# A change to a kernel

A Trainium2 kernel in raw Bass. Each change is traced through the code before it is run; then its result is given, and at the end why.

## The inputs

From the reference program:

~~~python
kernel_name = 'mk_sandwich_d2_jaxref_r8_50a198'
~~~

The reference program's inputs, by name, type and shape:

~~~text
L0_attn_x: float32 [16, 256, 128]
L0_attn_Wq: float32 [128, 128]
L0_attn_Wk: float32 [128, 128]
L0_attn_Wv: float32 [128, 128]
L0_attn_Wo: float32 [128, 128]
L0_ffn_wqkv: float32 [2, 128, 1536]
L0_ffn_q_scale: float32 [2, 64]
L0_ffn_k_scale: float32 [2, 64]
L0_ffn_wo: float32 [2, 512, 128]
L0_ffn_ln_g: float32 [2, 128]
L0_ffn_ln_b: float32 [2, 128]
L0_ffn_w1: float32 [2, 128, 682]
L0_ffn_b1: float32 [2, 682]
L0_ffn_w2: float32 [2, 341, 128]
L0_ffn_b2: float32 [2, 128]
L1_attn_W_in: float32 [128, 512]
L1_attn_conv_w: float32 [256, 4]
L1_attn_conv_b: float32 [256]
L1_attn_W_x: float32 [256, 96]
L1_attn_W_dt: float32 [64, 256]
L1_attn_b_dt: float32 [256]
L1_attn_A_log: float32 [256, 16]
L1_attn_D: float32 [256]
L1_attn_W_out: float32 [256, 128]
L1_ffn_w_gate: int32 [384, 128]
L1_ffn_w_up: int32 [384, 128]
L1_ffn_w_down: int32 [128, 384]
~~~

## The kernel

This version passes the check below. Parts that the changes do not touch are left out, as marked.

~~~python
import numpy as np
from contextlib import ExitStack, contextmanager
import concourse.bass as bass
from concourse import mybir
F32 = mybir.dt.float32
I32 = mybir.dt.int32
F32R = mybir.dt.float32r
ALU = mybir.AluOpType
ACT = mybir.ActivationFunctionType
AX = mybir.AxisListType
P = 128
BATCH, SEQ, DIM = 16, 256, 128
TPB = SEQ // P
NT = BATCH * TPB
LN_EPS = 1e-5
LEN_SCALE = 2.0 ** 8
AH, ADK = 16, 8
AG = 4
DEPTH, FH, FD, WIN = 2, 8, 64, 64
INNER = FH * FD
HID = DIM * 4 * 2 // 3
HCH = [(0, 114), (114, 114), (228, 113)]
MASKED = 1e30
DIN, NST, DTR, NCONV = 256, 16, 64, 4
CH = DIN // P
HID1 = 384
def shape_constants():
# ... lines 28 to 36 left out
    cosr, sinr = np.tile(cos, (AH, 1)), np.tile(sin * sign, (AH, 1))
# ... lines 38 to 71 left out
def flat(ap):
    return ap.rearrange("p a c -> p (a c)")
def build(nc, d, out, stop=99):
    ctx = ExitStack()
    names = {}
    def sb(name, shape, dt=F32):
        return ctx.enter_context(nc.sbuf_tensor(name, shape, dt))
    stage_semaphores = []
    def sem(name):
        stage_semaphores[-1].append(nc.alloc_semaphore(name=name))
        return stage_semaphores[-1][-1]
    @contextmanager
    def stage():
        stage_semaphores.append([])
        yield
        nc.clear_and_free_semaphores(stage_semaphores.pop())
        nc.all_engine_barrier()
    with ctx:
        X = sb("X", [P, NT, DIM])
        Z = sb("Z", [P, NT, DIM])
        Y = sb("Y", [P, NT, DIM])
        STAT = sb("STAT", [P, NT, 6])
        RSTD = sb("RSTD", [P, NT])
        NMR = sb("NMR", [P, NT])
        EPS = sb("EPS", [P, 2])
        ident = sb("ident", [P, P])
        ps = ctx.enter_context(nc.psum_tensor("ps", [P, 8, 512], F32))
        xv = d["x"].rearrange("b (t p) d -> p (b t) d", p=P)
        ov = out.rearrange("b (t p) d -> p (b t) d", p=P)
        x_in = nc.alloc_semaphore(name="x_in")
        passed = {}
        def wait_alone(e, semaphore, value):
            if e.engine not in passed:
                passed[e.engine] = nc.alloc_semaphore(name=f"passed_{len(passed)}")
            e.wait_ge(semaphore, value)
            e.sem_inc(passed[e.engine], 1)
# ... lines 108 to 110 left out
            def _(e):
                e.dma_start(X[:, :, :], xv).then_inc(x_in, 16)
                e.wait_ge(x_in, 16)
            @block.gpsimd
            def _(e):
                e.memset(ident[:, :], 0.0).then_inc(ident_zero, 1)
                e.memset(EPS[:, 0:1], LN_EPS)
                e.memset(EPS[:, 1:2], 1e-24)
                e.wait_ge(ident_zero, 1)
                e.affine_select(out=ident[:, :], in_=ident[:, :], compare_op=ALU.not_equal, fill=1.0,
                                base=0, pattern=[[-1, P]], channel_multiplier=1).then_inc(ident_made, 1)
        def norm_stats(tag, src, count):
# ... lines 123 to 125 left out
            with nc.Block() as block:
                @block.vector
                def _(e):
                    if count:
                        with e.Fori(0, NT // 4) as i:
                            for t in range(4):
                                e.bn_stats(STAT[:, bass.ds(i * 4 + t, 1), :].rearrange("p a c -> p (a c)"),
                                           src[:, bass.ds(i * 4 + t, 1), :].rearrange("p a c -> p (a c)")).then_inc(s_link, 1)
                        e.wait_ge(s_link, NT)
                    base = NT if count else 0
                    e.tensor_tensor(tmp, STAT[:, :, 1], STAT[:, :, 4], ALU.subtract).then_inc(s_link, 1)
# ... lines 137 to 145 left out
                def _(e):
                    e.preload_act_table_set("natural_log_exp_and_others")
                    e.wait_ge(s_sum, 1)
                    e.activation(sq, tmp, ACT.Ln, scale=1.0 / DIM, bias=EPS[:, 0:1]).then_inc(s_rstd, 1)
                    e.wait_ge(s_rstd, 1)
                    e.activation(RSTD[:, :], sq, ACT.Exp, scale=-0.5).then_inc(s_rstd, 1)
# ... lines 152 to 157 left out
                def _(e):
                    with e.Fori(0, NT // 4) as i:
                        for t in range(4):
                            k = bass.ds(i * 4 + t, 1)
                            e.activation(Z[:, k, :].rearrange("p a c -> p (a c)"), Z[:, k, :].rearrange("p a c -> p (a c)"),
                                         ACT.Identity, scale=RSTD[:, k], bias=NMR[:, k]).then_inc(s_t, 1)
                @block.vector
                def _(e):
                    with e.Fori(0, NT // 4) as i:
                        e.wait_ge(s_t, i * 4 + 4)
                        k = bass.ds(i * 4, 4)
                        e.tensor_tensor(X[:, k, :], X[:, k, :], Z[:, k, :], ALU.add).then_inc(s_x, 1)
        def store():
            s_out = sem("stored")
            with nc.Block() as block:
                @block.sync
                def _(e):
                    e.dma_start(ov, X[:, :, :]).then_inc(s_out, 16)
                    e.wait_ge(s_out, 16)
        def attention():
            with ExitStack() as c:
                def tb(name, shape, dt=F32):
                    return c.enter_context(nc.sbuf_tensor(name, shape, dt))
                W = tb("a_w", [P, 6, P])
# ... lines 182 to 189 left out
                QK = tb("a_qk", [P, 2, SEQ])
                QKh, QKl = tb("a_qk_high", [P, 2, SEQ], F32R), tb("a_qk_low", [P, 2, SEQ], F32R)
                QKX = tb("a_qkx", [P, 2, 4, 2, SEQ], F32R)
                VM = tb("a_VM", [P, 2, TPB, AG, AG, 32])
                NSB = NPT = 4
                SBS = tb("a_scores", [P, NSB, 2, SEQ])
                PR = tb("a_probs", [P, NSB, 2, SEQ])
                PT = tb("a_probsT", [P, NPT, 2, TPB, P])
                MN = tb("a_min", [P, 2, 32])
                RS = tb("a_rsum", [P, SEQ])
                OT = tb("a_oT", [P, SEQ])
# ... lines 201 to 203 left out
                S = {n: sem("a_" + n) for n in names}
                pairs = [(qt, r, sp) for qt in range(TPB) for r in range(AG) for sp in range(2)]
                NPAIR, NQUAD = len(pairs), len(pairs) // 2
                SBANK, TBANK, OBANK, XBANK = 0, 2, 4, 6
                def past(e, semaphore, value):
                    if not (isinstance(value, int) and value <= 0):
                        e.wait_ge(semaphore, value)
                def sequences(prepare, attend, finish):
                    def both(i, u, before, ahead):
                        for step in range(NPAIR):
                            attend(i, u, step, before)
                            if ahead is not None:
                                prepare(ahead, 1 - u, step)
                    for step in range(NPAIR):
                        prepare(0, 0, step)
                    both(0, 0, None, 1)
                    return both
                def run(e, prepare, attend, finish):
                    both = sequences(prepare, attend, finish)
                    with e.Fori(0, BATCH // 2 - 1) as k:
                        both(2 * k + 1, 1, 2 * k, 2 * k + 2)
                        both(2 * k + 2, 0, 2 * k + 1, 2 * k + 3)
                    both(BATCH - 1, 1, BATCH - 2, None)
                    for step in range(NPAIR):
                        finish(BATCH - 1, 1, step)
                with nc.Block() as block:
                    @block.sync
                    def _(e):
                        for n, name in enumerate(["wq", "wqr", "wk", "wkr", "wv", "wo0"]):
                            e.dma_start(W[:, n, :], d[name]).then_inc(S["w_in"], 16)
                        e.dma_start(rope[:, :, :], d["rope"]).then_inc(S["w_in"], 16)
                        e.dma_start(dist[:, :, :], d["dist"]).then_inc(S["w_in"], 16)
                        e.dma_start(onesm[:, :, :], d["onesmask"]).then_inc(S["w_in"], 16)
                        e.dma_start(copies_in[:, :, :, :], d["copies"]).then_inc(S["w_in"], 16)
                        e.wait_ge(S["w_in"], 160)
                    @block.gpsimd
                    def _(e):
                        e.memset(VM[:, :, :, :, :, :], 0.0).then_inc(S["vm_zero"], 1)
                        def halves(i):
                            past(e, S["low_ready"], i)
                            past(e, S["x_psum"], i * 4)
                            for n, s in enumerate(("rot_q", "rot_k")):
                                e.wait_ge(S[s], i + 1)
                                e.tensor_tensor(QK[:, n, :], rot[:, n, 0, :], rot[:, n, 1, :], ALU.add).then_inc(S["qk_ready"], 1)
                            e.wait_ge(S["high_ready"], i + 1)
                            e.tensor_tensor(QKl[:, :, :].rearrange("p a t -> p (a t)"), QK[:, :, :].rearrange("p a t -> p (a t)"),
                                            QKh[:, :, :].bitcast(F32).rearrange("p a t -> p (a t)"), ALU.subtract).then_inc(S["low_ready"], 1)
# ... lines 251 to 254 left out
                    def _(e):
                        e.wait_ge(S["vm_zero"], 1)
                        def prepare(i, u, step):
# ... lines 258 to 271 left out
                            if step == 7:
                                e.wait_ge(S["qk_ready"], i * 2 + 2)
                                past(e, S["x_psum"], i * 4)
                                e.activation(QKh[:, :, :], QK[:, :, :], ACT.Copy).then_inc(S["high_ready"], 1)
                            if step in (10, 12, 14, 15):
# ... lines 277 to 279 left out
                                e.activation(QKX[:, u, s, :, :].rearrange("p a t -> p (a t)"), ps[:, XBANK + s % 2, :], ACT.Copy)\
                                 .then_inc(S["x_ready"], 1)
                        def evac(i, p):
                            if p % 2:
                                e.wait_ge(S["pT_psum"], i * NPAIR + p + 1)
                                past(e, S["pv_done"], i * NQUAD + p // 2 - 1)
                                e.activation(PT[:, p % NPT, :, :, :].rearrange("p a b c -> p (a b c)"), ps[:, TBANK + p % 2, :],
                                             ACT.Copy).then_inc(S["pT_odd"], 1)
                        def finish(i, u, step):
                            if step < 2:
                                evac(i, NPAIR - 2 + step)
                            if step == 10:
                                wait_alone(e, S["z_psum"], i + 1)
                                e.activation(flat(Z[:, bass.ds(i * TPB, TPB), :]), ps[:, OBANK + u, 0:SEQ], ACT.Copy)\
                                 .then_inc(S["z_ready"], 1)
                        def attend(i, u, p, before):
                            past(e, S["pT_psum"], i * NPAIR + p - NSB + 1)
                            for a in range(2):
                                e.wait_ge(S["s_moved"], i * 2 * NPAIR + 2 * p + a + 1)
                                e.activation(PR[:, p % NSB, a, :], SBS[:, p % NSB, a, :], ACT.Exp, scale=-1.0,
                                             bias=MN[:, u, 2 * p + a:2 * p + a + 1]).then_inc(S["p_ready"], 1)
                            if p >= 2:
                                evac(i, p - 2)
                            if before is not None:
                                finish(before, 1 - u, p)
                        run(e, prepare, attend, finish)
                    @block.vector
                    def _(e):
                        e.wait_ge(S["w_in"], 160)
                        e.tensor_copy(copies[:, :, :, :], copies_in[:, :, :, :]).then_inc(S["copies_ready"], 1)
                        def prepare(i, u, step):
                            if step == 1:
                                e.wait_ge(S["xT_psum"], i + 1)
                                past(e, S["v_psum"], i)
                                e.tensor_copy(xT[:, :], ps[:, XBANK, 0:SEQ]).then_inc(S["xT_ready"], 1)
                            for at, n, ready, psum in ((3, 0, "rot_q", "q_psum"), (4, 1, "rot_k", "k_psum")):
                                if step == at:
                                    e.wait_ge(S[psum], i + 1)
                                    past(e, S["qk_ready"], i * 2)
                                    e.tensor_tensor(rot[:, n, :, :].rearrange("p a t -> p (a t)"), ps[:, XBANK + 1 - n, :],
                                                    rope[:, 2 * n:2 * n + 2, :].rearrange("p a t -> p (a t)"), ALU.mult).then_inc(S[ready], 1)
                        def evac(i, p):
                            if p % 2 == 0:
                                e.wait_ge(S["pT_psum"], i * NPAIR + p + 1)
                                past(e, S["pv_done"], i * NQUAD + p // 2 - 1)
                                e.tensor_copy(PT[:, p % NPT, :, :, :].rearrange("p a b c -> p (a b c)"), ps[:, TBANK + p % 2, :])\
                                 .then_inc(S["pT_even"], 1)
                        def finish(i, u, step):
                            if step < 2:
                                evac(i, NPAIR - 2 + step)
                            if step == 5:
                                e.wait_ge(S["pv_done"], (i + 1) * NQUAD)
                                e.reciprocal(RS[:, :], ps[:, OBANK + u, SEQ:2 * SEQ]).then_inc(S["rs_ready"], 1)
                                e.wait_ge(S["rs_ready"], i + 1)
# ... lines 334 to 340 left out
                        def attend(i, u, p, before):
                            qt, r, sp = pairs[p]
                            if not (isinstance(i, int) and i == 0 and p < NSB):
                                wait_alone(e, S["p_ready"], i * 2 * NPAIR + 2 * (p - NSB) + 2)
                            wait_alone(e, S["s_psum"], i * NPAIR + p + 1)
# ... lines 346 to 350 left out
                            if p >= 2:
                                evac(i, p - 2)
                            if before is not None:
                                finish(before, 1 - u, p)
                        run(e, prepare, attend, finish)
                    @block.tensor
                    def _(e):
                        e.wait_ge(S["w_in"], 160)
                        e.wait_ge(S["copies_ready"], 1)
                        def prepare(i, u, step):
# ... lines 361 to 380 left out
                            if step in (8, 10, 12, 14):
# ... lines 382 to 393 left out
                                ins.then_inc(S["x_psum"], 1)
                        def turn(i, p):
                            if p % 2:
                                past(e, S["pT_odd"], i * NQUAD + p // 2)
                            else:
                                past(e, S["pT_even"], i * NQUAD + p // 2)
                            e.wait_ge(S["p_ready"], i * 2 * NPAIR + 2 * p + 2)
                            for a in range(2):
                                for kb in range(TPB):
                                    at = (a * TPB + kb) * P
                                    ins = e.transpose(ps[:, TBANK + p % 2, at:at + P], PR[:, p % NSB, a, kb * P:(kb + 1) * P], ident[:, :])
                            ins.then_inc(S["pT_psum"], 1)
                        def weigh(i, u, k):
                            qt, r, _ = pairs[2 * k]
                            e.wait_ge(S["pT_even"], i * NQUAD + k + 1)
# ... lines 409 to 412 left out
                            for kb in range(TPB):
                                for what in range(2):
                                    for g in range(AG):
# ... lines 416 to 418 left out
                                        ins = e.matmul(ps[o, OBANK + u, at:at + P], w, PT[:, (2 * k + g // 2) % NPT, g % 2, kb, :],
                                                       start=(k == 0 and kb == 0 and what == 0), stop=(k == NQUAD - 1 and kb == TPB - 1),
                                                       skip_group_check=True)
                            ins.then_inc(S["pv_done"], 1)
                        def finish(i, u, step):
                            if step < 2:
                                turn(i, NPAIR - 2 + step)
                            if step in (1, 3):
                                weigh(i, u, NQUAD - 2 + step // 2)
                            if step == 9:
                                e.wait_ge(S["oT_ready"], i + 1)
                                for t in range(TPB):
                                    ins = e.matmul(ps[:, OBANK + u, t * P:(t + 1) * P], OT[:, t * P:(t + 1) * P], W[:, 5, :], start=True, stop=True)
                                ins.then_inc(S["z_psum"], 1)
                        def attend(i, u, p, before):
# ... lines 434 to 442 left out
                            if p >= 2:
                                turn(i, p - 2)
                            if p >= 5 and p % 2:
                                weigh(i, u, (p - 5) // 2)
                            if before is not None:
                                finish(before, 1 - u, p)
                        run(e, prepare, attend, finish)
        def make_y():
            y_made = sem("y_made")
            with nc.Block() as block:
                @block.scalar
                def _(e):
                    with e.Fori(0, NT // 4) as i:
                        for t in range(4):
                            k = bass.ds(i * 4 + t, 1)
                            e.activation(flat(Y[:, k, :]), flat(X[:, k, :]), ACT.Identity, scale=RSTD[:, k],
                                         bias=NMR[:, k]).then_inc(y_made, 1)
        def window_attention(l):
            c = ExitStack()
            with c:
                def tb(name, shape, dt=F32):
                    return c.enter_context(nc.sbuf_tensor(name + str(l), shape, dt))
                NC = INNER // P
# ... lines 466 to 469 left out
                SQ = tb("w_sq", [P, 2 * INNER])
                SS, RN = tb("w_ss", [P, 2, 2 * FH]), tb("w_rn", [P, 2, 2 * FH])
                QK = tb("w_qk", [P, 2 * INNER])
                RC, RSN = tb("w_rc", [P, 2 * INNER]), tb("w_rs", [P, 2, 2 * INNER])
                V = tb("w_v", [P, 4, INNER])
                QT, KT = tb("w_qT", [P, 2, NC, P]), tb("w_kT", [P, 2, NC, SEQ])
                SBS, PR = tb("w_scores", [P, 4, 2, 192]), tb("w_probs", [P, 4, 2, SEQ])
                PT = tb("w_probsT", [P, 4, 2, TPB, P])
                MN, SM = tb("w_min", [P, 4, 4, 2]), tb("w_sum", [P, 4, 4, 2])
                OT = tb("w_oT", [P, 2, NC, P])
                names = ("w_in zeroed tables yg_ready yT_psum hT_ready qk_psum v_psum sq_ready sum_ready ss_ready ln_ready rn_ready "
                         "v_ready qk_ready rs_ready rc_ready r_ready rT_psum rT_ready s_psum s_moved p_ready ri_ready n_ready pT_psum "
                         "pT_even pT_odd pv_done oT_ready o_psum y_ready").split()
                S = {n: sem(f"w{l}_{n}") for n in names}
                KEYS = [P, 192]
                SBANK, TBANK, OBANK, QBANK, YBANK, VBANK = 0, 2, 4, 5, 6, 7
                STEPS = 4
                def heads(s):
                    return [4 * (s // 2) + 2 * x + s % 2 for x in range(2)]
                def past(e, semaphore, value, alone=False):
                    if not (isinstance(value, int) and value <= 0):
                        (wait_alone if alone else lambda e, s, v: e.wait_ge(s, v))(e, semaphore, value)
                def run(e, step):
                    def steps(T, m):
                        for s in range(STEPS):
                            def pair(lag, f):
                                back, sp = divmod(s - lag, STEPS)
                                if not isinstance(T, int) or 0 <= T + back < NT:
                                    f(T + back, (m + back) % 4, sp)
                            def prep(at, f):
                                if (s - at) % STEPS == 0:
                                    ahead = 2 + (s - at) // STEPS
                                    if not isinstance(T, int) or 0 <= T + ahead < NT:
                                        f(T + ahead, (m + ahead) % 4)
                            step(pair, prep)
                    for T in range(-3, 4):
                        steps(T, T % 4)
                    with e.Fori(1, NT // 4 - 1) as k:
                        for m in range(4):
                            steps(4 * k + m, m)
                    for T in range(NT - 4, NT + 3):
                        steps(T, T % 4)
                with nc.Block() as block:
                    @block.sync
                    def _(e):
                        e.dma_start(wqkv[:, :], d["wqkv"][l]).then_inc(S["w_in"], 16)
                        e.dma_start(wo[:, :, :], d["wo"][l].rearrange("(c p) n -> p c n", p=P)).then_inc(S["w_in"], 16)
                        e.dma_start(xpos[:, :, :, :], d["xpos"]).then_inc(S["w_in"], 16)
                        e.dma_start(wmask[:, :, :], d["wmask"]).then_inc(S["w_in"], 16)
                        for n, name in enumerate(("qs", "ks")):
                            row = d[name][l:l + 1, :]
                            e.dma_start(scl[:, 2 * n, :], row.to_broadcast([P, FD])).then_inc(S["w_in"], 16)
                            for x in range(2):
# ... lines 523 to 527 left out
                    def _(e):
# ... lines 529 to 534 left out
                        def sines(T, m, n):
                            past(e, S["rT_psum"], 2 * (T - 1))
                            e.wait_ge(S["qk_ready"], 2 * T + n + 1)
                            src = QK[:, n * INNER:(n + 1) * INNER].rearrange("p (h x c) -> p h x c", h=FH, x=2)
                            dst = RSN[:, m % 2, n * INNER:(n + 1) * INNER].rearrange("p (h x c) -> p h x c", h=FH, x=2)
                            tab = xpos[:, m % TPB, 2 * n + 1, :].rearrange("p (x c) -> p x c", x=2)
                            for x in range(2):
                                e.tensor_tensor(dst[:, :, x, :], src[:, :, 1 - x, :],
                                                tab[:, x, :].unsqueeze(1).to_broadcast([P, FH, FD // 2]), ALU.mult)\
                                 .then_inc(S["rs_ready"], 1)
                        def divide(T, m, s):
                            t = m % TPB
                            n, to = KEYS[t], 0 if t == 0 else WIN
                            wait_alone(e, S["ri_ready"], T * STEPS + s + 1)
                            for x in range(2):
                                pr = PR[:, s, x, to:to + n]
                                e.tensor_scalar(pr, pr, SM[:, m, s, x:x + 1], 1.0, ALU.mult, ALU.mult).then_inc(S["n_ready"], 1)
                        def step(pair, prep):
                            pair(2, divide)
                            prep(4, lambda T, m: sines(T, m, 0))
                            prep(5, lambda T, m: sines(T, m, 1))
                        run(e, step)
                    @block.scalar
                    def _(e):
                        e.preload_act_table_set("natural_log_exp_and_others")
                        e.wait_ge(S["zeroed"], 2)
                        def stream(T, m):
                            past(e, S["yT_psum"], T - 1, alone=True)
                            e.activation(yg[:, m % 2, :], flat(Y[:, bass.ds(T, 1), :]), ACT.Copy).then_inc(S["yg_ready"], 1)
                        def squares(T, m):
                            past(e, S["ss_ready"], T)
                            for n in range(2):
                                e.wait_ge(S["qk_psum"], 2 * T + n + 1)
                                e.activation(SQ[:, n * INNER:(n + 1) * INNER], ps[:, QBANK + n, :], ACT.Square).then_inc(S["sq_ready"], 1)
                        def roots(T, m):
                            rn = RN[:, m % 2, :]
                            e.wait_ge(S["ss_ready"], T + 1)
                            e.activation(rn, SS[:, m % 2, :], ACT.Ln, scale=LEN_SCALE ** 2).then_inc(S["ln_ready"], 1)
                            e.wait_ge(S["ln_ready"], T + 1)
                            e.activation(rn, rn, ACT.Exp, scale=-0.5).then_inc(S["rn_ready"], 1)
                        def values(T, m):
                            e.wait_ge(S["v_psum"], T + 1)
                            e.activation(V[:, m, :], ps[:, VBANK, :], ACT.Copy).then_inc(S["v_ready"], 1)
                        def queries(T, m):
                            e.wait_ge(S["rT_psum"], 2 * T + 1)
                            e.activation(QT[:, m % 2, :, :], ps[:, VBANK, :].rearrange("p (c q) -> p c q", q=P), ACT.Copy)\
                             .then_inc(S["rT_ready"], 1)
                        def keys(T, m):
                            e.wait_ge(S["rT_psum"], 2 * T + 2)
                            e.activation(KT[:, m // 2, :, m % 2 * P:(m % 2 + 1) * P], ps[:, VBANK, :].rearrange("p (c q) -> p c q", q=P),
                                         ACT.Copy).then_inc(S["rT_ready"], 1)
                        def exps(T, m, s):
                            t = m % TPB
                            n, to = KEYS[t], 0 if t == 0 else WIN
                            past(e, S["pT_psum"], T * STEPS + s - 3)
                            for x in range(2):
                                e.wait_ge(S["s_moved"], (T * STEPS + s) * 2 + x + 1)
                                e.activation(PR[:, s, x, to:to + n], SBS[:, s, x, 0:n], ACT.Exp, scale=-1.0,
                                             bias=MN[:, m, s, x:x + 1], accum_out=SM[:, m, s, x:x + 1]).then_inc(S["p_ready"], 1)
                        def evac(T, m, s):
                            if s % 2 == 1:
                                t = m % TPB
                                e.wait_ge(S["pT_psum"], T * STEPS + s + 1)
                                past(e, S["pv_done"], (T - 1) * 2 + s // 2 + 1)
                                e.activation(PT[:, s, :, 0:t + 1, :], ps[:, TBANK + 1, 0:2 * (t + 1) * P]
                                             .rearrange("p (a k q) -> p a k q", a=2, q=P), ACT.Copy).then_inc(S["pT_odd"], 1)
                        def out_copy(T, m, s):
                            if s % 2 == 1:
                                b = s // 2
                                past(e, S["o_psum"], T - 1)
                                e.wait_ge(S["pv_done"], 2 * T + b + 1)
                                e.activation(OT[:, m % 2, 2 * b:2 * b + 2, :],
                                             ps[:, OBANK, 2 * b * P:(2 * b + 2) * P].rearrange("p (c q) -> p c q", q=P), ACT.Copy)\
                                 .then_inc(S["oT_ready"], 1)
                        def step(pair, prep):
                            prep(4, roots)
                            pair(4, evac)
                            prep(5, values)
                            pair(5, out_copy)
                            pair(1, exps)
                            prep(2, squares)
                            prep(-1, stream)
                            prep(6, queries)
                            prep(7, keys)
                        run(e, step)
                    @block.vector
                    def _(e):
                        e.wait_ge(S["tables"], TPB)
                        e.wait_ge(S["zeroed"], 2)
                        def shift(T, m):
                            t, yT = m % TPB, ps[:, YBANK, 0:P]
                            past(e, S["v_psum"], T)
                            e.wait_ge(S["yT_psum"], T + 1)
                            e.tensor_copy(hT[0:64, t * P:(t + 1) * P], yT[0:64, :]).then_inc(S["hT_ready"], 1)
                            e.tensor_copy(hT[64:128, t * P + 1:(t + 1) * P + 1], yT[64:128, :]).then_inc(S["hT_ready"], 1)
                        def lengths(T, m):
                            ss = SS[:, m % 2, :]
                            e.wait_ge(S["sq_ready"], 2 * T + 2)
                            e.tensor_reduce(ss, SQ[:, :].rearrange("p (h c) -> p h c", c=FD), AX.X, ALU.add).then_inc(S["sum_ready"], 1)
                            e.wait_ge(S["sum_ready"], T + 1)
                            e.tensor_scalar(ss, ss, 1e-24, None, ALU.max).then_inc(S["ss_ready"], 1)
                        def norm(T, m):
                            e.wait_ge(S["rn_ready"], T + 1)
                            past(e, S["rs_ready"], 4 * T)
                            for n in range(2):
                                e.tensor_tensor(QK[:, n * INNER:(n + 1) * INNER].rearrange("p (h c) -> p h c", c=FD),
                                                ps[:, QBANK + n, :].rearrange("p (h c) -> p h c", c=FD),
                                                RN[:, m % 2, n * FH:(n + 1) * FH].unsqueeze(2).to_broadcast([P, FH, FD]), ALU.mult)\
                                 .then_inc(S["qk_ready"], 1)
                        def cosines(T, m):
                            for n in range(2):
                                e.wait_ge(S["qk_ready"], 2 * T + n + 1)
                                e.tensor_tensor(RC[:, n * INNER:(n + 1) * INNER].rearrange("p (h c) -> p h c", c=FD),
                                                QK[:, n * INNER:(n + 1) * INNER].rearrange("p (h c) -> p h c", c=FD),
                                                xpos[:, m % TPB, 2 * n, :].unsqueeze(1).to_broadcast([P, FH, FD]), ALU.mult)\
                                 .then_inc(S["rc_ready"], 1)
                        def rotate(T, m):
                            e.wait_ge(S["rc_ready"], 2 * T + 2)
                            e.wait_ge(S["rs_ready"], 4 * T + 4)
                            e.tensor_tensor(RSN[:, m % 2, :], RC[:, :], RSN[:, m % 2, :], ALU.add).then_inc(S["r_ready"], 1)
                        def move(T, m, s):
                            t = m % TPB
                            n = KEYS[t]
                            past(e, S["p_ready"], (T - 1) * STEPS * 2 + 2 * s + 2)
                            wait_alone(e, S["s_psum"], T * STEPS + s + 1)
                            for x in range(2):
                                e.tensor_tensor_reduce(SBS[:, s, x, 0:n], ps[:, SBANK + s % 2, x * 192:x * 192 + n], wmask[:, t, 0:n],
                                                       1.0, 3.0e38, ALU.add, ALU.min, accum_out=MN[:, m, s, x:x + 1])\
                                 .then_inc(S["s_moved"], 1)
                        def invert(T, m, s):
                            e.wait_ge(S["p_ready"], (T * STEPS + s) * 2 + 2)
                            e.reciprocal(SM[:, m, s, :], SM[:, m, s, :]).then_inc(S["ri_ready"], 1)
                        def evac(T, m, s):
                            if s % 2 == 0:
                                t = m % TPB
                                e.wait_ge(S["pT_psum"], T * STEPS + s + 1)
                                past(e, S["pv_done"], (T - 1) * 2 + s // 2 + 1)
                                e.tensor_copy(PT[:, s, :, 0:t + 1, :], ps[:, TBANK, 0:2 * (t + 1) * P]
                                              .rearrange("p (a k q) -> p a k q", a=2, q=P)).then_inc(S["pT_even"], 1)
                        def residual(T, m, s):
                            if s == STEPS - 1:
                                e.wait_ge(S["o_psum"], T + 1)
                                r = bass.ds(T, 1)
                                e.tensor_tensor(flat(Y[:, r, :]), ps[:, QBANK, 0:P], flat(Y[:, r, :]), ALU.add).then_inc(S["y_ready"], 1)
                        def step(pair, prep):
                            pair(7, residual)
                            prep(6, rotate)
                            prep(4, norm)
                            pair(4, evac)
                            pair(1, move)
                            pair(2, invert)
                            prep(1, shift)
                            prep(3, lengths)
                            prep(4, cosines)
                        run(e, step)
                    @block.tensor
                    def _(e):
                        e.wait_ge(S["w_in"], 160)
                        def turn_stream(T, m):
                            e.wait_ge(S["yg_ready"], T + 1)
                            past(e, S["qk_ready"], 2 * T)
                            e.transpose(ps[:, YBANK, 0:P], yg[:, m % 2, :], ident[:, :]).then_inc(S["yT_psum"], 1)
                        def project(T, m, n):
                            at = m % TPB * P
                            return e.matmul(ps[:, QBANK + n, :], hT[:, at:at + P], wqkv[:, n * INNER:(n + 1) * INNER], start=True, stop=True)
                        def project_qk(T, m):
                            e.wait_ge(S["hT_ready"], 2 * T + 2)
                            past(e, S["y_ready"], T - 3)
                            for n in range(2):
                                project(T, m, n).then_inc(S["qk_psum"], 1)
                        def project_v(T, m):
                            past(e, S["rT_ready"], 2 * T)
                            project(T, m, 2).then_inc(S["v_psum"], 1)
                        def turn_rotated(T, m, n):
                            e.wait_ge(S["r_ready"], T + 1)
                            if n == 0:
                                e.wait_ge(S["v_ready"], T + 1)
                            else:
                                e.wait_ge(S["rT_ready"], 2 * T + 1)
                            for c4 in range(NC):
                                ins = e.transpose(ps[:, VBANK, c4 * P:(c4 + 1) * P],
                                                  RSN[:, m % 2, n * INNER + c4 * P:n * INNER + (c4 + 1) * P], ident[:, :])
                            ins.then_inc(S["rT_psum"], 1)
                        def scores(T, m, s):
                            t, a = m % TPB, s % 2
                            if s == 0:
                                e.wait_ge(S["rT_ready"], 2 * T + 2)
                            past(e, S["s_moved"], (T * STEPS + s - 1) * 2)
                            r, n, k0 = slice(64 * a, 64 * a + 64), KEYS[t], 0 if t == 0 else t * P - WIN
                            for x in range(2):
                                ins = e.matmul(ps[:, SBANK + s % 2, x * 192:x * 192 + n], QT[r, m % 2, 2 * (s // 2) + x, :],
                                               KT[r, m // 2, 2 * (s // 2) + x, k0:k0 + n], start=True, stop=True)
                            ins.then_inc(S["s_psum"], 1)
                        def taken(T, s):
                            past(e, S["pT_odd"] if s % 2 else S["pT_even"], 2 * T + s // 2 + 1)
                        def turn(T, m, s):
                            t = m % TPB
                            taken(T + (s - 2) // STEPS, (s - 2) % STEPS)
                            e.wait_ge(S["n_ready"], (T * STEPS + s) * 2 + 2)
                            for x in range(2):
                                for kb in range(t + 1):
                                    at = (x * (t + 1) + kb) * P
                                    ins = e.transpose(ps[:, TBANK + s % 2, at:at + P], PR[:, s, x, kb * P:(kb + 1) * P], ident[:, :])
                            ins.then_inc(S["pT_psum"], 1)
                        def weigh(T, m, s):
                            if s % 2 == 0:
                                return
# ... lines 742 to 745 left out
                            for x in range(2):
                                for kb in reversed(range(t + 1)):
                                    r = slice(0 if kb == t else WIN, P)
                                    for a in range(2):
                                        h = heads(2 * b + a)[x]
                                        ins = e.matmul(ps[64 * a:64 * a + 64, OBANK, (2 * b + x) * P:(2 * b + x + 1) * P],
                                                       V[r, (m - t + kb) % 4, h * FD:(h + 1) * FD], PT[r, 2 * b + a, x, kb, :],
                                                       start=(kb == t), stop=(kb == 0))
                            ins.then_inc(S["pv_done"], 1)
                        def out_project(T, m, s):
                            if s == STEPS - 1:
                                e.wait_ge(S["oT_ready"], 2 * T + 2)
                                if not isinstance(T, int) or T + 4 <= NT:
                                    e.wait_ge(S["qk_ready"], 2 * (T + 4))
                                for c4 in range(NC):
                                    ins = e.matmul(ps[:, QBANK, 0:P], OT[:, m % 2, c4, :], wo[:, c4, :], start=(c4 == 0), stop=(c4 == NC - 1))
                                ins.then_inc(S["o_psum"], 1)
                        def step(pair, prep):
                            pair(6, out_project)
                            prep(1, turn_stream)
                            pair(3, turn)
                            pair(5, weigh)
                            prep(2, project_qk)
                            prep(4, project_v)
                            prep(6, lambda T, m: turn_rotated(T, m, 0))
                            prep(7, lambda T, m: turn_rotated(T, m, 1))
                            pair(0, scores)
                        run(e, step)
        def gelu_ffn(l):
            c = ExitStack()
            with c:
                def tb(name, shape, dt=F32):
                    return c.enter_context(nc.sbuf_tensor(name + str(l), shape, dt))
                G, TG = 2, 2 * TPB
                NG = BATCH // G
# ... lines 781 to 785 left out
                HN = tb("g_hn", [P, BATCH, SEQ])
                yg, hT = tb("g_yg", [P, TG, DIM]), tb("g_hT", [P, G, SEQ])
                HC, SQ, RT = tb("g_hc", [P, G * SEQ]), tb("g_sq", [P, G * SEQ]), tb("g_rt", [P, G * SEQ])
                GL, HG = tb("g_gl", [114, 3, G * SEQ]), tb("g_hg", [114, 3, G * SEQ])
                names = ("w_in zeroed w1_scaled b1_psum b1_ready yg_ready yT_psum hT_ready hc_psum hc_ready sq_ready var_psum ln_ready rt_ready "
                         "hn_ready a_psum g_psum gl_ready hg_ready o_psum y_ready").split()
                S = {n: sem(f"g{l}_{n}") for n in names}
                with nc.Block() as block:
                    @block.sync
                    def _(e):
                        e.dma_start(W1[:, :], d["w1"][l]).then_inc(S["w_in"], 16)
                        for n, (o, m) in enumerate(HCH):
                            e.dma_start(W2[0:m, n, :], d["w2b"][l, o:o + m, :]).then_inc(S["w_in"], 16)
                            for x in range(2):
                                e.dma_start(B1[0:m, x, n:n + 1], d["b1"][l, x * HID + o:x * HID + o + m].unsqueeze(1)).then_inc(S["w_in"], 16)
                        e.dma_start(W2[113:114, 2, :], d["w2b"][l, HID:HID + 1, :]).then_inc(S["w_in"], 16)
                        e.dma_start(lgb[:, 0:1], d["lg"][l].unsqueeze(1)).then_inc(S["w_in"], 16)
                        e.dma_start(lgb[:, 1:2], d["lb"][l].unsqueeze(1)).then_inc(S["w_in"], 16)
                        e.dma_start(center[:, :], d["center"]).then_inc(S["w_in"], 16)
                        e.wait_ge(S["w_in"], 14 * 16)
                    @block.gpsimd
                    def _(e):
                        e.memset(hT[:, :, 0:1], 0.0).then_inc(S["zeroed"], 1)
                        e.memset(mean[:, :], 1.0 / DIM).then_inc(S["zeroed"], 1)
                        e.memset(HG[:, :, :], 1.0).then_inc(S["zeroed"], 1)
# ... lines 811 to 829 left out
                    def _(e):
# ... lines 831 to 847 left out
                        with e.Fori(0, NG) as i:
# ... lines 849 to 855 left out
                            k = bass.ds(i * TG, TG)
                            e.tensor_tensor(flat(Y[:, k, :]), ps[:, 6, :], flat(Y[:, k, :]), ALU.add).then_inc(S["y_ready"], 1)
                    @block.tensor
                    def _(e):
# ... lines 860 to 878 left out
                        with e.Fori(0, NG) as i:
# ... lines 880 to 886 left out
                            e.wait_ge(S["hg_ready"], i * 3 + 3)
                            e.wait_ge(S["y_ready"], i)
                            for t in range(TG):
                                for n, (o, m) in enumerate(HCH):
# ... lines 891 to 894 left out
        def state_space():
            c = ExitStack()
            with c:
                def tb(name, shape, dt=F32):
                    return c.enter_context(nc.sbuf_tensor(name, shape, dt))
                G, TG = 2, 2 * TPB
                NG = BATCH // G
                T = G * SEQ
# ... lines 903 to 905 left out
                A, D = tb("m_A", [P, CH, NST]), tb("m_D", [P, CH])
                U = tb("m_u", [P, CH, BATCH, SEQ])
                ZS = tb("m_z", [P, CH, BATCH, SEQ])
                DT = tb("m_dt", [P, CH, BATCH, SEQ])
                BC = tb("m_bc", [2 * NST, BATCH, SEQ])
                names = ("w_in xn_ready xT_psum xT_ready in_psum xb_ready z_ready tap conv_ready u_ready dbl_psum dl_ready bc_ready "
                         "dt_psum dt_ready padded").split()
                S = {n: sem("m_" + n) for n in names}
                c1 = ExitStack()
                with c1:
                    xn, xT = c1.enter_context(nc.sbuf_tensor("m_xn", [P, TG, P], F32)), c1.enter_context(nc.sbuf_tensor("m_xT", [P, T], F32))
                    XB = c1.enter_context(nc.sbuf_tensor("m_xb", [P, CH, G, SEQ + NCONV - 1], F32))
                    CV = c1.enter_context(nc.sbuf_tensor("m_cv", [P, CH, G, SEQ], F32))
                    DL = c1.enter_context(nc.sbuf_tensor("m_dl", [DTR, T], F32))
                    with nc.Block() as block:
                        @block.sync
                        def _(e):
                            e.dma_start(Win[:, :], d["w_in"]).then_inc(S["w_in"], 16)
                            e.dma_start(Wx[:, :, :], d["w_x"].rearrange("(c p) n -> p c n", p=P)).then_inc(S["w_in"], 16)
                            e.dma_start(Wdt[:, :], d["w_dt"]).then_inc(S["w_in"], 16)
                            e.dma_start(Wout[:, :, :], d["w_out"].rearrange("(c p) n -> p c n", p=P)).then_inc(S["w_in"], 16)
                            e.dma_start(cw[:, :, :], d["conv_w"].rearrange("(c p) n -> p c n", p=P)).then_inc(S["w_in"], 16)
                            e.dma_start(A[:, :, :], d["a_log"].rearrange("(c p) n -> p c n", p=P)).then_inc(S["w_in"], 16)
                            for tile, name in ((cb, "conv_b"), (bdt, "b_dt"), (D, "d_skip")):
                                e.dma_start(tile[:, :], d[name]).then_inc(S["w_in"], 16)
                            e.wait_ge(S["w_in"], 144)
                        @block.gpsimd
                        def _(e):
                            e.memset(XB[:, :, :, 0:NCONV - 1], 0.0).then_inc(S["padded"], 1)
# ... lines 935 to 1005 left out
                NQ = 4
                PIECES = [(q, ch) for q in range(NST // NQ) for ch in range(CH)]
                NPC, NBUF = len(PIECES), 2
                sel = tb("m_sel", [2 * NST, 2 * NST, P])
                BB = tb("m_bb", [P, NQ, SEQ])
                DA = tb("m_da", [P, NBUF, NQ, SEQ])
                DU = tb("m_du", [P, CH, SEQ])
                GT = tb("m_gt", [P, CH, SEQ])
                HB = Y[:, :, :].rearrange("p t d -> p (t d)").rearrange("p (k n s) -> p k n s", n=NQ, s=SEQ)
                NH = 4
                SPN = 1024
                names2 = ("sel_in a_ready zeroed abs exp ln dt_ready du_ready b_psum c_psum bb_ready da_ready dbx_ready h_ready hc_ready hc_used "
                          "skip_ready g_ready o_psum z_ready stat").split()
                R = {n: sem("s_" + n) for n in names2}
# ... lines 1020 to 1022 left out
                    def _(e):
                        e.dma_start(sel[:, :, :], d["select"]).then_inc(R["sel_in"], 16)
                        e.wait_ge(R["sel_in"], 16)
# ... lines 1026 to 1144 left out
        def silu_ffn():
            c = ExitStack()
            with c:
                def tb(name, shape, dt=F32):
                    return c.enter_context(nc.sbuf_tensor(name, shape, dt))
                G, TG = 2, 2 * TPB
                NG, NCH, T = BATCH // G, HID1 // P, G * SEQ
                WI = tb("f_wi", [P, 3, HID1], I32)
                W = tb("f_w", [P, 3, HID1])
                xn, xT = tb("f_xn", [P, TG, P]), tb("f_xT", [P, T])
                SG, H = tb("f_sg", [P, NCH, T]), tb("f_h", [P, NCH, T])
                names = "w_in w_float w_ready xn_ready xT_psum xT_ready g_psum u_psum sg_ready h_ready o_psum z_ready stat".split()
                S = {n: sem("f_" + n) for n in names}
                with nc.Block() as block:
                    @block.sync
                    def _(e):
                        e.dma_start(WI[:, 0, :], d["wg"]).then_inc(S["w_in"], 16)
                        e.dma_start(WI[:, 1, :], d["wu"]).then_inc(S["w_in"], 16)
                        e.dma_start(WI[:, 2, :].rearrange("p (c n) -> p c n", c=NCH), d["wd"].rearrange("(c p) n -> p c n", p=P))\
                         .then_inc(S["w_in"], 16)
                        e.wait_ge(S["w_in"], 48)
# ... lines 1166 to 1251 left out
CONST = ["rope", "dist", "headmask", "onesmask", "xpos", "wmask"]
def kernel(**inputs):
# ... lines 1254 to 1274 left out
    for name, a in feed.items():
        a = _np.ascontiguousarray(a)
        arrays["in_" + name] = a
        aps[name] = nc.dram_tensor("in_" + name, a.shape, _mybir.dt.from_np(a.dtype), kind="ExternalInput").ap()
    y = nc.dram_tensor("out_x", (BATCH, SEQ, DIM), _mybir.dt.float32, kind="ExternalOutput").ap()
# ... lines 1280 to 1283 left out
~~~

## The check

Each version is built for the chip and then run in the instruction-level simulator with its race detector on. The run must end, and the outputs must be finite and agree with the reference within bounds. A version can fail by a data race, a semaphore race, a deadlock, NaN or inf, wrong values, a read of memory that it has not written, or a refusal by the build. The simulator fills memory that was never written with NaN and refuses most reads of bytes that still belong to an earlier tile.

## Change 1, to the kernel above

~~~diff
--- before.py
+++ after.py
@@ -507,7 +507,7 @@
                     with e.Fori(1, NT // 4 - 1) as k:
                         for m in range(4):
                             steps(4 * k + m, m)
-                    for T in range(NT - 4, NT + 3):
+                    for T in range(NT - 4, NT + 4):
                         steps(T, T % 4)
                 with nc.Block() as block:
                     @block.sync
@@ -573,6 +573,7 @@
                             e.wait_ge(S["ln_ready"], T + 1)
                             e.activation(rn, rn, ACT.Exp, scale=-0.5).then_inc(S["rn_ready"], 1)
                         def values(T, m):
+                            past(e, S["pv_done"], 2 * (T - 2 - m % 2))
                             e.wait_ge(S["v_psum"], T + 1)
                             e.activation(V[:, m, :], ps[:, VBANK, :], ACT.Copy).then_inc(S["v_ready"], 1)
                         def queries(T, m):
@@ -608,10 +609,10 @@
                                  .then_inc(S["oT_ready"], 1)
                         def step(pair, prep):
                             prep(4, roots)
-                            pair(4, evac)
+                            pair(5, evac)
+                            pair(7, out_copy)
+                            pair(1, exps)
                             prep(5, values)
-                            pair(5, out_copy)
-                            pair(1, exps)
                             prep(2, squares)
                             prep(-1, stream)
                             prep(6, queries)
@@ -677,10 +678,10 @@
                                 r = bass.ds(T, 1)
                                 e.tensor_tensor(flat(Y[:, r, :]), ps[:, QBANK, 0:P], flat(Y[:, r, :]), ALU.add).then_inc(S["y_ready"], 1)
                         def step(pair, prep):
-                            pair(7, residual)
+                            pair(11, residual)
                             prep(6, rotate)
                             prep(4, norm)
-                            pair(4, evac)
+                            pair(5, evac)
                             pair(1, move)
                             pair(2, invert)
                             prep(1, shift)
@@ -699,7 +700,7 @@
                             return e.matmul(ps[:, QBANK + n, :], hT[:, at:at + P], wqkv[:, n * INNER:(n + 1) * INNER], start=True, stop=True)
                         def project_qk(T, m):
                             e.wait_ge(S["hT_ready"], 2 * T + 2)
-                            past(e, S["y_ready"], T - 3)
+                            past(e, S["y_ready"], T - 4)
                             for n in range(2):
                                 project(T, m, n).then_inc(S["qk_psum"], 1)
                         def project_v(T, m):
@@ -755,16 +756,17 @@
                         def out_project(T, m, s):
                             if s == STEPS - 1:
                                 e.wait_ge(S["oT_ready"], 2 * T + 2)
-                                if not isinstance(T, int) or T + 4 <= NT:
-                                    e.wait_ge(S["qk_ready"], 2 * (T + 4))
+                                past(e, S["y_ready"], T)
+                                if not isinstance(T, int) or T + 5 <= NT:
+                                    e.wait_ge(S["qk_ready"], 2 * (T + 5))
                                 for c4 in range(NC):
                                     ins = e.matmul(ps[:, QBANK, 0:P], OT[:, m % 2, c4, :], wo[:, c4, :], start=(c4 == 0), stop=(c4 == NC - 1))
                                 ins.then_inc(S["o_psum"], 1)
                         def step(pair, prep):
-                            pair(6, out_project)
+                            pair(10, out_project)
                             prep(1, turn_stream)
-                            pair(3, turn)
-                            pair(5, weigh)
+                            pair(4, turn)
+                            pair(6, weigh)
                             prep(2, project_qk)
                             prep(4, project_v)
                             prep(6, lambda T, m: turn_rotated(T, m, 0))
~~~

### Trace

1. Hunks, in order.
 - `run`: the tail range ends at NT+3 instead of NT+2.
 - Scalar `values`: new wait on `pv_done` before writing V[m].
 - Scalar `step`: `evac` lag 4→5, `out_copy` lag 5→7, `exps` now before `values`. Touches PT, ps bank 3, bank 4, OT.
 - Vector `step`: `residual` lag 7→11, `evac` lag 4→5. Touches bank 5, bank 2, Y.
 - Tensor `project_qk`: the `y_ready` threshold drops from T-3 to T-4 (bank 5).
 - `out_project`: new `y_ready` wait of T, and `qk_ready` goes from 2(T+4) to 2(T+5).
 - Tensor `step`: `out_project` 6→10, `turn` 3→4, `weigh` 5→6.

2. Slot arithmetic. With slot = 4T+s of the driver, `pair(lag, f)` runs item j=4T'+s' at slot j+lag, and `prep(at, f)` runs T' at slot 4T'-8+at.
 - Tensor: turn_stream 4T-7, project_qk 4T-6, project_v 4T-4, rotated 4T-2 and 4T-1, scores j, turn j+4, weigh j+6, out_project 4T+13.
 - Scalar: squares 4T-6, roots 4T-4, values 4T-3, queries 4T-2, keys 4T-1, exps j+1, evac j+5, out_copy j+7.
 - Vector: lengths 4T-5, norm 4T-4, move j+1, invert j+2, evac j+5, residual 4T+14.
 - GpSimd: divide j+2.

3. Are all items issued? NT is 32. The last residual is slot 4·31+14=138. The new tail runs to T=35, slot 143, so everything is issued. In the `Fori`, T is 4..27. Lag 11 gives back -3 or -2, so the smallest T' is 1. Lag 10 at s=1 gives divmod(-9,4)=(-3,3), T'=1..24. T=3 in the prologue issues residual 0 (slot 14), and the loop continues at slot 16. No item is skipped or doubled.

4. Bank 5 (QBANK). Order on tensor: project_qk(T+4) at 4T+10, out_project(T) at 4T+13, project_qk(T+5) at 4T+14.
 - out_project(T) overwrites columns 0:128 of projection T+4. Norm increments `qk_ready` twice, so 2(T+5) means norm(T+4) is done. Norm follows `rn_ready`, which follows `ss_ready` and `sq_ready`, so squares has read it too.
 - project_qk(T+5) waits for y_ready (T+5)-4=T+1, which is residual(T) done. The numbers match.
 - Tail: T=27 waits for 64, all norms. T=28..31 skip that wait, and tensor has already passed 64. With no later project_qk, out_project(30) could overwrite residual(29)'s source, but `past(e, S["y_ready"], T)` asks for 30. This closes it.

5. Can these waits cycle? out_project(T), tensor slot 4T+13, needs norm(T+4) at vector 4T+12, which needs project_qk(T+4) at 4T+10. It also needs out_copy(T,3) at scalar 4T+10, and residual(T-1) at vector 4T+10, whose o_psum comes from tensor 4T+9. All are earlier. For T=0, `past` drops the zero wait.

6. Bank 6 is both QBANK+1 and YBANK. turn_stream(T) still waits for qk_ready 2T, and project_qk(T) still waits for hT_ready 2T+2. Neither slot moved.

7. V buffer. values(T) overwrites V of T-4. `weigh` reads `V[r, (m - t + kb) % 4, ...]`, so an even tile is last read by its odd successor. T=8: V of tile 4 is read until weigh of tile 5, pv_done 12; the formula gives 2(8-2-0)=12. T=9: tile 5, pv_done 12; the formula gives 2(9-2-1)=12. T=4: tile 0 is needed through tile 1, 4; the formula gives 4. Exact.

8. Does the new wait deadlock? For T even it needs weigh(T-3,3), j=4T-9, tensor slot 4T-3, the same slot as values.
 - Ahead of it on tensor: out_project(T-4) needs norm(T), vector 4T-4; turn_stream(T+1) needs stream(T+1), scalar 4T-5; turn(4T-7) needs divide at 4T-5 and evac(4T-9) at scalar 4T-4.
 - weigh itself needs evac(4T-9) at 4T-4, and evac(4T-10) at vector 4T-5.
 - None needs values(T). rotated(T), which needs v_ready T+1, is at tensor 4T-2. At scalar 4T-3, exps(4T-4) needs scores(4T-4) at tensor 4T-4. No cycle.

9. PR and the TBANK pair.
 - exps(j) waits for pT_psum j-3, meaning turn(j-4), tensor slot j, before scores(j) in that slot. The margin is now small but the order works: turn(j-4) needs divide at slot j-2 and evac(j-6) at j-1.
 - turn(j) uses `taken` for j-2, slot j+3, before j+4.
 - evac of PT[s] waits for weigh of the previous tile: for even s, weigh(j-3) at j+3; for odd s, weigh(j-4) at j+2. Both precede j+5.

10. OT has two slots. out_copy(T) waits for o_psum T-1, meaning out_project(T-2) at 4T+5. out_copy(T,1) is at 4T+8. Ordered and reachable.

11. Bank 4 (OBANK). out_copy(j) reads it on ScalarE while weigh(j+2) writes it. The Trainium skill's PSUM page makes a simultaneous access to one bank and quadrant a collision, even on different columns.
 - Before the change, out_copy(j) sat at scalar j+5 and odd evac(j+2) at j+6, so weigh(j+2)'s wait on pT_odd would also have implied the copy.
 - Now evac(j+2) is at j+7, issued ahead of out_copy(j) in the same slot, and that implication is gone. An explicit oT_ready wait in `weigh` would order the two.
 - `weigh`'s opening lines 742 to 745 are left out. If such a wait exists for out_copy(j), scalar slot j+7 precedes tensor slot j+8 and it can be met. Its presence cannot be read, so this stays an open risk and not a finding.

12. Y and operands. Residual(T) at 4T+14 writes Y[T]; stream(T) read it at 4T-9, and o_psum depends on it through the whole chain. No new operand or tensor is introduced, and the semaphores keep one producer engine each. SM and MN are four tiles deep; divide(j-16) is long past.

13. Weighing. All printed thresholds were adjusted consistently with the new lags, including the two hazards that the longer lags open (V reuse and the tail of bank 5). The riskiest printed access is values(T) over V, closed by `past(e, S["pv_done"], 2 * (T - 2 - m % 2))`. The remaining doubt is the unprinted bank 4 wait in `weigh`, which would show as a data race. The forecast is a pass.

Verdict before the run: it passes the check (chance of passing: 76 in 100).

### Result

The version passed the check.

## Why change 1 passed

A near version failed with a data race:

~~~text
RaceCondition: Single-core race (core 0)
WRITE(w_v0) without proper synchronization with prior op READ(w_v0) which is PE instruction #4130, but this WRITE is only synchronized with PE instructions through #4118.
Prior Instruction I-6080 :  PE Matmult out=[dt.float32@ps_set+2304:[[4096, 64], [1, 128]]] in=[dt.float32@w_probsT0_set+132096:[[2048, 64], [1, 128]], dt.float32@w_v0_set+131328:[[2048, 64], [1, 64]]] start_tensor_calc=False stop_tensor_calc=True tile_size=(64, 64) tile_position=(64, 0) 
[cut]
~~~

From that version to this one:

~~~diff
--- before.py
+++ after.py
@@ -574,4 +574,5 @@
                             e.activation(rn, rn, ACT.Exp, scale=-0.5).then_inc(S["rn_ready"], 1)
                         def values(T, m):
+                            past(e, S["pv_done"], 2 * (T - 2 - m % 2))
                             e.wait_ge(S["v_psum"], T + 1)
                             e.activation(V[:, m, :], ps[:, VBANK, :], ACT.Copy).then_inc(S["v_ready"], 1)
@@ -610,7 +611,7 @@
                             prep(4, roots)
                             pair(5, evac)
-                            prep(5, values)
                             pair(7, out_copy)
                             pair(1, exps)
+                            prep(5, values)
                             prep(2, squares)
                             prep(-1, stream)
@@ -756,4 +757,5 @@
                             if s == STEPS - 1:
                                 e.wait_ge(S["oT_ready"], 2 * T + 2)
+                                past(e, S["y_ready"], T)
                                 if not isinstance(T, int) or T + 5 <= NT:
                                     e.wait_ge(S["qk_ready"], 2 * (T + 5))
~~~

The riskiest place is the reuse of V. `values(T)` overwrites the slot of tile T-4. For even T that slot is last read by the odd tile T-3, in `weigh` with `kb == 0`, through `V[r, (m - t + kb) % 4, ...]`.

In the passing kernel, `pair(5, weigh)` ran that last weigh at driver slot 4T-4, just before `prep(4, project_v)` in the same slot. The `v_psum` wait in `values` therefore covered it. With `pair(6, weigh)` it moves to slot 4T-3, after `project_v(T)`, and `v_psum` no longer implies it.

The near version has the late weigh without the new wait. Its message names a WRITE of `w_v0` against the read by PE instruction #4130, with PE known only through #4118. The cut report prints `start_tensor_calc=False stop_tensor_calc=True`, which fits the `kb == 0` matmul of an odd tile.

The line `past(e, S["pv_done"], 2 * (T - 2 - m % 2))` closes it. T=4 waits for 4, covering tiles 0 and 1. T=8 waits for 12, through tile 5. T=9 also waits for 12, enough because tile 5 is the last reader of its own V.

The deciding rule comes from the code and the message: an overwrite must be ordered after the last read.

The trace in hindsight. The forecast was right. Step 7 decided it by recounting the `pv_done` thresholds, and step 8 showed that the new wait can be met.

Step 11 left bank 4 open because the opening of `weigh` is left out. Its slot counts hold: odd `evac(j+2)` now precedes `out_copy(j)` in slot j+7. The pass means only that the simulator reported no race there; whether its detector compares different columns of one bank is not shown. An `oT_ready` wait in the hidden lines is likely but not shown, and the chip was not run. The trace did not say what had protected V before: weigh's place ahead of `project_v`.

To carry over. When a consumer stage in a software pipeline is given a larger lag, recheck each buffer it reads: a producer's wait on another semaphore may have covered the last read only through the old issue order.
